# A change to a kernel

A Trainium2 kernel in raw Bass. Each change is traced through the code before it is run; then its result is given, and at the end why.

## The inputs

From the reference program:

~~~python
kernel_name = 'mk_recurrent_d1_jaxref_r4_831326'
_drawn_inputs = setup_inputs
def setup_inputs(seed: int=0):
    np.random.seed(seed)
    _w = jnp.asarray
    def _L0_attn_setup():
        import jax, jax.numpy as jnp
        import numpy as np
        from math import sqrt
        EMBED_DIM = 256
        NUM_HEADS = 16
        HEAD_DIM = EMBED_DIM // NUM_HEADS
        CAUSAL = True
        key = jax.random.key(seed)
        ks = jax.random.split(key, 5)
        B, S, E = (2, 512, EMBED_DIM)
        x = jax.random.normal(ks[0], (B, S, E), dtype=jnp.float32)
        scale = 1.0 / sqrt(E)
        Wq = jax.random.normal(ks[1], (E, E), dtype=jnp.float32) * scale
        Wk = jax.random.normal(ks[2], (E, E), dtype=jnp.float32) * scale
        Wv = jax.random.normal(ks[3], (E, E), dtype=jnp.float32) * scale
        Wo = jax.random.normal(ks[4], (E, E), dtype=jnp.float32) * scale
        return {'x': x, 'Wq': Wq, 'Wk': Wk, 'Wv': Wv, 'Wo': Wo}
    _L0_attn_in = _L0_attn_setup()
    def _L0_ffn_setup():
        import jax, jax.numpy as jnp
        import numpy as np
        DIM = 256
        HIDDEN = 768
        SCALE = 1.0 / 127.0
        def _dequant(w_int, dtype):
            return w_int.astype(dtype) * jnp.asarray(SCALE, dtype)
        key = jax.random.key(seed)
        k_x, k_g, k_u, k_d = jax.random.split(key, 4)
        x = jax.random.normal(k_x, (4, 512, DIM), dtype=jnp.float32)
        w_gate = jax.random.randint(k_g, (HIDDEN, DIM), -127, 128, dtype=jnp.int32)
        w_up = jax.random.randint(k_u, (HIDDEN, DIM), -127, 128, dtype=jnp.int32)
        w_down = jax.random.randint(k_d, (DIM, HIDDEN), -127, 128, dtype=jnp.int32)
        return {'x': x, 'w_gate': w_gate, 'w_up': w_up, 'w_down': w_down}
    _L0_ffn_in = _L0_ffn_setup()
    _d = {'L0_attn_x': _L0_attn_in['x'], 'L0_attn_Wq': _L0_attn_in['Wq'], 'L0_attn_Wk': _L0_attn_in['Wk'], 'L0_attn_Wv': _L0_attn_in['Wv'], 'L0_attn_Wo': _L0_attn_in['Wo'], 'L0_ffn_w_gate': _L0_ffn_in['w_gate'], 'L0_ffn_w_up': _L0_ffn_in['w_up'], 'L0_ffn_w_down': _L0_ffn_in['w_down']}
    _x0 = _d['L0_attn_x']
    _d['L0_attn_x'] = jax.random.normal(jax.random.fold_in(jax.random.key(seed), 1), (16, 512, 256), dtype=_x0.dtype)
    del _x0
    return _d
def setup_inputs(seed=0):
    import zlib
    import numpy as np
    out = dict(_drawn_inputs(seed))
    spreads = {}
    factors = {}
    for name, (base, spread) in spreads.items():
        noise = np.random.default_rng([zlib.crc32(name.encode()), seed]).standard_normal(out[name].shape)
        drawn = base * np.exp(spread * noise) if base else spread * noise
        out[name] = jnp.asarray(drawn.astype(out[name].dtype))
    for name, factor in factors.items():
        out[name] = (out[name] * factor).astype(out[name].dtype)
    return out
~~~

## The kernel

This version passes the check below.

~~~python
import concourse.bass as bass
from concourse import mybir
from contextlib import ExitStack
FP32, F32R, BF16, INT32 = mybir.dt.float32, mybir.dt.float32r, mybir.dt.bfloat16, mybir.dt.int32
ACT = mybir.ActivationFunctionType
ALU = mybir.AluOpType
AX = mybir.AxisListType
P = 128
B, S, E = 16, 512, 256
H = 16
D = E // H
F = 768
KT = E // P
FT = F // P
TT = S // P
PAIRS = H // 2
HALF = 2 * P
STACK = 64
MROW = 3
VW = D + 1
SCALE_W = 1.0 / 127.0
SCALE_S = 1.0 / D ** 0.5
EPS = 1e-5
MASKED = -3.0e38
COUNT = dict(
    f_gm=3, d_gm=3, f_tr=2, d_xm=1, f_qk=4, f_v=2, f_gg=FT, f_gu=FT, f_dn=2, f_op=2, f_mt=2, f_sm=22, f_st=20, f_pv=12,
    d_ln=3, d_rs=1, d_rc=2, d_xn=1, d_xh=2, d_xl=2, d_qh=4, d_ql=4, d_v=2, d_t=FT, d_a=FT, d_h=FT,
    d_hh=FT, d_hl=FT, d_t2=2, d_g=2, d_y=2, d_fin=2, d_nmh=2, d_nml=2, d_sm=22, d_ex=20,
    d_mk=20, d_ov=4, d_on=2, d_oh=2, d_ol=2)
MAXIMA = [(i, range(j, j + together)) for first in (0, PAIRS // 2) for i, together in ((0, 4), (1, 2), (2, 1), (3, 1))
          for j in range(first, first + PAIRS // 2, together)]
PIECES = [[(0, 0, 0)], [(1, 0, 0)], [(0, 3, 384), (0, 1, 0)], [(1, 3, 384), (1, 1, 0)], [(0, 2, 0), (1, 2, 256)]]
RELEASED = dict(gm="d_gm", tr="d_xl", qk="d_ql", v="d_v", gg="d_a", gu="d_h", dn="d_g", op="d_y", mt="d_nml", sm="d_sm", st="d_ex")
RING = 7
SLOTS = 5
SCORES = 20
def table(text):
    units = [u.split() for u in text.split(",")]
    return [(kind, int(ahead), int(k), tuple(int(c) for c in "".join(at))) for kind, ahead, k, *at in units]
HEAD = table("""
    la 0 0, lb 0 0, wt 0 0, tr 0 0 5, xr 0 0, ld 1 0, tr 0 1 3, wt 0 1, wt 0 2, qk 0 0 5, wt 0 3, qk 0 1 6, gg 0 0 3, la 1 0,
    gg 0 1 5, wt 0 4, gg 0 2 0, ls 0 0, qk 0 2 6, gu 0 0 5, sm 0 0 34, mk 0 0 34, ls 0 1, sm 0 1 56, mk 0 1 56, sm 0 2 01,
    mk 0 2 01, sm 0 3 34, mk 0 3 34, lt 1 0, qk 0 3 2, sm 0 4 56, mk 0 4 56, gu 0 1 0, lm 1 0, sm 0 5 12, sm 0 6 56, ld 2 0,
    mk 0 5 12, mk 0 6 56, gm 0 0 3, sm 0 7 01, mk 0 7 01, sm 0 8 56, sm 0 9 34, mk 0 8 56, ls 0 2, mk 0 9 34, sm 0 10 01,
    mk 0 10 01, wt 0 5, gm 0 1 2, hs 0 0, wt 0 6, ls 0 3, v 0 0 5, hs 0 1, rw 0 0, sm 0 11 34, mt 0 0 0, gg 0 3 6,
    mk 0 11 34, gu 0 2 2, gm 0 2 6, fl 0 0, sm 0 12 01, hs 0 2, mk 0 12 01, sm 0 13 34, mk 0 13 34, st 0 0 56, v 0 1 2,
    sm 0 14 56, st 0 1 01, lc 1 0, mk 0 14 56, st 0 2 34, st 0 3 56, sm 0 15 01, mk 0 15 01, st 0 4 34, pv 0 0, sm 0 16 01,
    st 0 5 56, pv 0 1, fl 0 1, lb 1 0, st 0 6 23, la 2 0, sm 0 17 45, if 0 0, mk 0 16 01, mk 0 17 45, gg 0 4 6, gu 0 3 0,
    gu 0 4 5, sm 0 18 34, sm 0 19 12, mk 0 18 34, mk 0 19 12, gg 0 5 0, gu 0 5 5, lx 1 0, dn 0 0 6, sm 0 20 45, hs 0 3,
    st 0 7 12, mk 0 20 45, qk 1 0 0, pv 0 2, st 0 8 23, sm 0 21 56, mk 0 21 56, qk 1 1 4, hs 0 4, ls 1 0, mt 0 1 0, v 1 0 5,
    ls 1 1, st 0 9 12, lm 2 0, pv 0 3, gg 1 0 0, gu 1 0 6, qk 1 2 5, st 0 10 12, st 0 11 34, pv 0 4, pv 0 5, st 0 12 56,
    sm 1 0 01, ls 1 2, hs 0 5, mk 1 0 01, sm 1 1 34, mk 1 1 34, qk 1 3 2, gg 1 1 1, sm 1 2 56, st 0 13 34, od 0 0, mk 1 2 56,
    dn 0 1 0, st 0 14 12, sm 1 3 56, sm 1 4 34, mk 1 3 56, mk 1 4 34, pv 0 6, pv 0 7, sm 1 5 56, hs 1 0, mk 1 5 56,
    st 0 15 12, ls 1 3, sm 1 6 34, mk 1 6 34, gu 1 1 0, sm 1 7 56, sm 1 8 34, mk 1 7 56, st 0 16 12, mk 1 8 34, gg 1 2 0,
    pv 0 8, sm 1 9 56, sm 1 10 12, mk 1 9 56, mk 1 10 12, gg 1 3 4, lc 2 0, v 1 1 0, sm 1 11 56, hs 1 1, mk 1 11 56,
    st 0 17 23, gu 1 2 0, gu 1 3 1, mt 1 0 2, st 0 18 34, sm 1 12 56, lt 2 0, mk 1 12 56, gg 1 4 0, sm 1 13 34, st 0 19 12,
    hs 1 2, sm 1 14 56, mk 1 13 34, lb 2 0, mk 1 14 56, pv 0 9, or 0 0, pv 0 10, sm 1 15 34, st 1 0 01, mk 1 15 34, gu 1 4 2,
    sm 1 16 01, st 1 1 34, st 1 2 56, mk 1 16 01, gg 1 5 2, ob 0 0, st 1 3 34, pv 0 11, sm 1 17 56, mk 1 17 56, zr 0 0,
    gu 1 5 0, sm 1 18 12, mk 1 18 12, on 0 0, lx 2 0, st 1 4 34, dn 1 0 6, hs 1 3, qk 2 0 1, os 0 0, ls 2 0, qk 2 1 4,
    sm 1 19 23, ls 2 1, mk 1 19 23, hs 1 4, sm 1 20 56, od 0 1, st 1 5 01, pv 1 0, pv 1 1, mk 1 20 56, st 1 6 01, pv 1 2,
    st 1 7 23, sm 1 21 45, mk 1 21 45, st 1 8 01, v 2 0 6, mt 1 1 2, gg 2 0 3, pv 1 3, sm 2 0 01, sm 2 1 45, or 0 1,
    mk 2 0 01, hs 1 5, ob 0 1, mk 2 1 45, st 1 9 23, qk 2 2 6, pv 1 4, st 1 10 23, st 1 11 45, on 0 1, sm 2 2 01, mk 2 2 01,
    pv 1 5, gu 2 0 6, st 1 12 01, st 1 13 34, os 0 1, od 1 0, pv 1 6, sm 2 3 01, mk 2 3 01, sm 2 4 56, mk 2 4 56, st 1 14 34,
    qk 2 3 2, ls 2 2, dn 1 1 3, sm 2 5 56, st 1 15 01, pv 1 7, or 1 0, mk 2 5 56, sm 2 6 34, ls 2 3, st 1 16 01, mk 2 6 34,
    op 0 0 2, sm 2 7 01, st 1 17 45, mk 2 7 01, op 0 1 6, sm 2 8 45, hs 2 0, sm 2 9 01, mk 2 8 45, st 1 18 23, pv 1 8,
    mk 2 9 01, sm 2 10 45, sm 2 11 23, xr 1 0, mk 2 10 45, mk 2 11 23, st 1 19 01, gg 2 1 6, mt 2 0 4, sm 2 12 01,
    mk 2 12 01, gu 2 1 5, v 2 1 3, sm 2 13 01, mk 2 13 01, sm 2 14 45, hs 2 1, mk 2 14 45, gg 2 2 6, pv 1 9, sm 2 15 01,
    mk 2 15 01, st 2 0 34, pv 1 10""")
PERIOD = table("""
    ld 2 0, on 0 0, zr 0 0, ob 0 0, pv 0 11, sm 1 16 45, lt 2 0, st 1 1 01, la 2 0, st 1 2 23, mk 1 16 45, lm 2 0, gg 1 3 6,
    os 0 0, lc 2 0, gu 1 2 1, gg 1 4 2, st 1 3 34, pv 1 0, st 1 4 56, sm 1 17 01, st 1 5 34, mk 1 17 01, od 0 1, gu 1 3 2,
    sm 1 18 56, mk 1 18 56, hs 1 2, sm 1 19 01, st 1 6 34, mk 1 19 01, lb 2 0, pv 1 1, pv 1 2, sm 1 20 23, mk 1 20 23,
    st 1 7 56, sm 1 21 01, mk 1 21 01, pv 1 3, st 1 8 23, or 0 1, st 1 9 45, ob 0 1, gg 1 5 6, lx 2 0, gu 1 4 0, gu 1 5 3,
    dn 1 0 1, hs 1 3, mt 1 1 5, qk 2 0 2, on 0 1, hs 1 4, gg 2 0 0, qk 2 1 6, gu 2 0 5, hs 1 5, gg 2 1 1, qk 2 2 0, ls 2 0,
    os 0 1, dn 1 1 6, gu 2 1 5, ls 2 1, st 1 10 12, st 1 11 34, pv 1 4, pv 1 5, sm 2 0 01, mk 2 0 01, ls 2 2, sm 2 1 56,
    st 1 12 34, mk 2 1 56, op 0 0 2, sm 2 2 34, sm 2 3 01, mk 2 2 34, mk 2 3 01, qk 2 3 6, ls 2 3, op 0 1 2, hs 2 0,
    sm 2 4 34, st 1 13 01, od 1 0, sm 2 5 56, mk 2 4 34, mk 2 5 56, v 2 0 2, sm 2 6 34, mk 2 6 34, st 1 14 01, sm 2 7 56,
    mk 2 7 56, pv 1 6, sm 2 8 34, mk 2 8 34, st 1 15 12, xr 1 0, sm 2 9 56, mk 2 9 56, pv 1 7, st 1 16 34, sm 2 10 01,
    mk 2 10 01, or 1 0, pv 1 8, sm 2 11 56, st 1 17 23, mk 2 11 56, mt 2 0 0, gg 2 2 1, sm 2 12 34, st 1 18 56, mk 2 12 34,
    hs 2 1, v 2 1 2, st 1 19 01, sm 2 13 56, mk 2 13 56, pv 1 9, sm 2 14 23, mk 2 14 23, sm 2 15 01, st 2 0 56, mk 2 15 01,
    pv 1 10""")
TAIL = table("""
    ob 0 0, st 1 1 23, sm 1 16 45, on 0 0, mk 1 16 45, st 1 2 01, pv 0 11, sm 1 17 56, od 0 1, mk 1 17 56, st 1 3 34,
    sm 1 18 12, mk 1 18 12, os 0 0, pv 1 0, st 1 4 56, st 1 5 01, sm 1 19 34, mk 1 19 34, gu 1 2 2, st 1 6 56, sm 1 20 01,
    mk 1 20 01, hs 1 2, pv 1 1, pv 1 2, sm 1 21 45, mk 1 21 45, st 1 7 01, st 1 8 23, or 0 1, pv 1 3, mt 1 1 4, st 1 9 56,
    dn 1 0 0, on 0 1, pv 1 4, ob 0 1, pv 1 5, st 1 10 34, st 1 11 56, gg 1 3 1, os 0 1, st 1 12 34, st 1 13 56, pv 1 6,
    od 1 0, or 1 0, st 1 14 01, st 1 15 34, gu 1 3 2, st 1 16 56, st 1 17 01, pv 1 7, st 1 18 34, pv 1 8, ob 1 0, op 0 0 6,
    st 1 19 34, on 1 0, pv 1 9, pv 1 10, pv 1 11, od 1 1, op 0 1 0, os 1 0, hs 1 3, gg 1 4 2, gu 1 4 3, or 1 1, gg 1 5 3,
    hs 1 4, ob 1 1, gu 1 5 0, hs 1 5, zr 0 0, os 1 1, xr 1 0, zr 1 0, on 1 1, dn 1 1 6, op 1 0 1, op 1 1 4""")
BRANCH = [kind for kind, *_ in HEAD].index("if")
def build(nc, x, xT, wqT, wkT, wvT, woT, wgT, wuT, wdT, out, scratch_o, scratch_r, scratch_m):
    with ExitStack() as ctx:
        def sb(name, shape, dt=FP32):
            return ctx.enter_context(nc.sbuf_tensor(name, shape, dt))
        def sem(name):
            return ctx.enter_context(nc.semaphore(name))
        W = {w: [sb(f"w{w}_{part}", [P, k, n]) for part in ("hi", "lo")]
             for w, k, n in (("k", KT, E), ("q", KT, E), ("v", KT, E), ("g", KT, F), ("u", KT, F), ("d", FT, E), ("o", KT, E))}
        XR = sb("x_again", [P, TT, E])
        XIN = sb("x_in", [P, TT, E])
        XTR = sb("x_transposed", [P, KT, S])
        ROWS = sb("mean_and_rstd", [P, S, 2])
        STATS = sb("stats", [P, TT, 6])
        MV = sb("mv", [P, TT, 2])
        VAR = sb("var", [P, TT])
        MINUS_HALF = sb("minus_half", [P, TT])
        XT = [sb(f"xt_{part}", [P, KT, S]) for part in ("hi", "lo")]
        QKP = [sb(f"qk_{part}", [P, 2, S]) for part in ("hi", "lo")]
        QS = [sb(f"q_stack{i}", [P, PAIRS, S]) for i in range(2)]
        KS = [sb(f"k_stack{i}", [P, PAIRS, S]) for i in range(2)]
        V = [sb(f"v{i}", [P, TT, H, VW]) for i in range(2)]
        MX = sb("row_max", [P, 2, P])
        NM = [sb(f"neg_max_{part}", [64, P]) for part in ("hi", "lo")]
        PR = sb("probs", [P, SLOTS, 2, 512])
        O = sb("o", [P, S])
        OC = sb("o_compact", [P, S])
        SUMS = sb("sums", [64, 64])
        RSUMS = sb("sum_reciprocals", [64, 64])
        RDEN = sb("o_reciprocals", [P, S])
        OT = [sb(f"o_{part}", [P, KT, S]) for part in ("hi", "lo")]
        T = sb("gated", [P, 3, 2 * HALF])
        HT = [sb(f"h_{part}", [P, FT, HALF]) for part in ("hi", "lo")]
        GATES = sb("gates", [P, 2, TT, E])
        LOW = sb("low_parts", [P, 4])
        LOWROW = GATES[0:1, 1, TT - 1, 0:P]
        LOW1 = sb("low_parts_all", [1, 1])
        FLAG = sb("no_low_parts", [1, 1], INT32)
        IDF = sb("identity", [P, P])
        PICK = sb("mask_rows_bf16", [P, 2, P], BF16)
        MASK = sb("causal_mask", [P, 4, 64], BF16)
        ZERO = sb("zeros", [P, 512], BF16)
        PS = ctx.enter_context(nc.psum_tensor("bank", [P, RING, 512], FP32))
        PVB = ctx.enter_context(nc.psum_tensor("values", [P, 512], FP32))
        sems = {name: sem(name) for name in COUNT}
        s_flag, s_lowrow, s_half = sem("s_flag"), sem("s_lowrow"), sem("s_half")
        s_first = [sem(f"s_first{t}") for t in range(TT)]
        s_const, s_fixed = sem("s_const"), sem("s_fixed")
        s_zeros, s_ones, s_kfill, s_qfill = sem("s_zeros"), sem("s_ones"), sem("s_kfill"), sem("s_qfill")
        s_w = {w: sem(f"s_w{w}") for w in W}
        c_wf, c_wh, c_wl = sem("c_wf"), sem("c_wh"), sem("c_wl")
        s_xr, s_sum, s_rst, s_xt, s_mr, s_bc = sem("s_xr"), sem("s_sum"), sem("s_rst"), sem("s_xt"), sem("s_mr"), sem("s_bc")
        s_x, s_out, s_zero, s_rows, s_ost = sem("s_x"), sem("s_out"), sem("s_zero"), sem("s_rows"), sem("s_ost")
        s_m = [sem(f"s_m{i}") for i in range(2)]
        s_stack = [sem(f"s_stack{i}") for i in range(4)]
        s_oc = [sem(f"s_oc{i}") for i in range(2)]
        def r(ap):
            return ap.bitcast(F32R)
        def both(banks):
            return PS[:, banks[0]:banks[1] + 1:banks[1] - banks[0], :]
        def nth(name, beta, k):
            return beta * COUNT[name] + k + 1
        def wait(e, s, value):
            if value > 0:
                e.wait_ge(s, value)
        def after(e, name, beta, k):
            wait(e, sems[name], nth(name, beta, k))
        def signal(ins, name):
            ins.then_inc(sems[name], 1)
        def parts_product(dst, lhs, rhs, start, stop, parts=((0, 0), (0, 1), (1, 0))):
            for j, (a, b) in enumerate(parts):
                last = nc.tensor.matmul(dst, r(lhs[a]), r(rhs[b]), start=start and j == 0,
                                        stop=stop and j == len(parts) - 1)
            return last
        def weights_split(e, beta, w):
            if beta == 0:
                wait(e, c_wl, ORDER.index(w) + 1)
        short = [False]
        def u_ld(en, e, beta, par, k, banks, prev):
            if en == "sp":
                if beta == 1:
                    after(e, "f_tr", 0, 1)
                after(e, "d_ln", beta - 1, 0)
                e.dma_start(XIN[:], x[beta].rearrange("(t p) e -> p t e" if beta == 0 else "(p t) e -> p t e", p=P)).then_inc(s_x, 16)
        def u_xr(en, e, beta, par, k, banks, prev):
            if en == "sp":
                wait(e, s_out, 32 * beta)
                e.dma_start(XR[:], x[beta].rearrange("(t p) e -> p t e", p=P)).then_inc(s_xr, 16)
        def u_la(en, e, beta, par, k, banks, prev):
            if en == "dve":
                if beta > 0:
                    wait(e, s_x, 16 * beta)
                for t in range(TT):
                    if beta == 0:
                        e.wait_ge(s_first[t], 16)
                    last = e.bn_stats(STATS[:, t, :], XIN[:, t, :])
                signal(last, "d_ln")
                after(e, "d_ln", beta, 0)
                wait(e, s_mr, 16 * (beta - 1))
                for t in range(TT):
                    last = e.bn_aggr(MV[:, t, :], STATS[:, t, :])
                signal(last, "d_ln")
                after(e, "d_ln", beta, 1)
                signal(e.tensor_scalar_add(VAR[:], MV[:, :, 1], EPS), "d_ln")
            elif en == "pool":
                after(e, "d_ln", beta, 2)
                wait(e, s_mr, 16 * (beta - 1))
                signal(e.tensor_tensor(MV[:, :, 1], VAR[:], MINUS_HALF[:], ALU.pow), "d_rs")
        def u_lm(en, e, beta, par, k, banks, prev):
            if en == "sp":
                after(e, "d_rs", beta, 0)
                e.dma_start(scratch_m.rearrange("(p t) j -> p t j", p=P), MV[:]).then_inc(s_mr, 16)
        def u_lc(en, e, beta, par, k, banks, prev):
            if en == "sp":
                wait(e, s_mr, 16 * beta)
                after(e, "d_xn", beta - 1, 0)
                e.dma_start(ROWS[:], scratch_m.rearrange("(o s) j -> o s j", o=1).to_broadcast([P, S, 2])).then_inc(s_bc, 16)
        def u_lt(en, e, beta, par, k, banks, prev):
            if en == "sp":
                after(e, "d_xl", beta - 1, 1)
                e.dma_start(XTR[:], xT[beta].rearrange("(k p) s -> p k s", p=P)).then_inc(s_xt, 16)
        def u_lb(en, e, beta, par, k, banks, prev):
            if beta == 0 and en == "dve":
                after(e, "d_rs", 0, 0)
                for t in range(TT):
                    last = e.tensor_scalar(XIN[:, t, :], XIN[:, t, :], MV[:, t, 0:1], MV[:, t, 1:2],
                                           ALU.subtract, ALU.mult)
                signal(last, "d_xn")
            elif beta > 0 and en == "pool":
                wait(e, s_xt, 16 * beta)
                wait(e, s_bc, 16 * beta)
                mean, rstd = [ROWS[:, :, j].rearrange("p (o s) -> p o s", o=1).to_broadcast([P, KT, S]) for j in range(2)]
                signal(e.tensor_tensor(XTR[:], XTR[:], mean, ALU.subtract), "d_xm")
                after(e, "d_xm", beta - 1, 0)
                signal(e.tensor_tensor(XTR[:], XTR[:], rstd, ALU.mult), "d_xn")
        def u_lx(en, e, beta, par, k, banks, prev):
            if en == "act":
                after(e, "d_xn", beta, 0)
                for name, last in (("f_qk", 3), ("f_v", 1), ("f_gg", FT - 1), ("f_gu", FT - 1)):
                    after(e, name, beta - 1, last)
                e.activation(r(XT[0][:]).rearrange("p k s -> p (k s)"), XTR[:].rearrange("p k s -> p (k s)"), ACT.Copy)\
                 .then_inc(sems["d_xh"], 2)
            elif en == "dve":
                after(e, "d_xh", beta, 1)
                e.tensor_tensor(r(XT[1][:]), XTR[:], XT[0][:], ALU.subtract).then_inc(sems["d_xl"], 2)
        def u_tr(en, e, beta, par, k, banks, prev):
            if en == "pe":
                after(e, "d_xn", beta, 0)
                prev(e)
                for t in range(TT):
                    last = e.transpose(PS[:, banks[0], t * P:(t + 1) * P], XIN[:, t, k * P:(k + 1) * P], IDF[:])
                signal(last, "f_tr")
            elif en == "act":
                after(e, "f_tr", beta, k)
                signal(e.activation(r(XT[0][:, k, :]), PS[:, banks[0], :], ACT.Copy), "d_xh")
            elif en == "dve":
                after(e, "d_xh", beta, k)
                signal(e.tensor_tensor(r(XT[1][:, k, :]), PS[:, banks[0], :], XT[0][:, k, :], ALU.subtract), "d_xl")
        def u_qk(en, e, beta, par, k, banks, prev):
            w, m = "kqkq"[k], k // 2
            if en == "pe":
                after(e, "d_xl", beta, 1)
                weights_split(e, beta, w)
                prev(e)
                for t in range(KT):
                    last = parts_product(PS[:, banks[0], :], [part[:, t, m * P:(m + 1) * P] for part in W[w]],
                                         [part[:, t, :] for part in XT], t == 0, t == KT - 1)
                signal(last, "f_qk")
            elif en == "act":
                after(e, "f_qk", beta, k)
                wait(e, s_stack[(k + 2) % 4], 48 * (beta + k // 2))
                signal(e.activation(r(QKP[0][:, k % 2, :]), PS[:, banks[0], :], ACT.Copy), "d_qh")
            elif en == "dve":
                after(e, "d_qh", beta, k)
                signal(e.tensor_tensor(r(QKP[1][:, k % 2, :]), PS[:, banks[0], :], QKP[0][:, k % 2, :], ALU.subtract), "d_ql")
        def u_ls(en, e, beta, par, k, banks, prev):
            if en == "sp":
                m = k // 2
                after(e, "d_ql", beta, k)
                half = slice(m * PAIRS // 2, (m + 1) * PAIRS // 2)
                if beta == 0:
                    e.wait_ge((s_kfill, s_qfill)[k % 2], m + 1)
                stack, order = ((KS[par], (0, 0, 1)), (QS[par], (0, 1, 0)))[k % 2]
                for n, part in enumerate(order):
                    e.dma_start(stack[n:P:4, half, :], QKP[part][:, k % 2, :]).then_inc(s_stack[k], 16)
        def u_v(en, e, beta, par, k, banks, prev):
            if en == "pe":
                after(e, "d_xl", beta, 1)
                weights_split(e, beta, "v")
                prev(e)
                for j in range(2):
                    t = 2 * k + j
                    for kt in range(KT):
                        last = parts_product(PS[:, banks[0], j * E:(j + 1) * E], [part[:, kt, t * P:(t + 1) * P] for part in XT],
                                             [part[:, kt, :] for part in W["v"]], kt == 0, kt == KT - 1)
                signal(last, "f_v")
            elif en == "act":
                after(e, "f_v", beta, k)
                if beta < 2:
                    e.wait_ge(s_const, 18)
                signal(e.activation(V[par][:, 2 * k:2 * k + 2, :, 0:D].rearrange("p t h d -> p (t h) d"),
                                    PS[:, banks[0], :].rearrange("p (h d) -> p h d", d=D), ACT.Copy), "d_v")
        def gate_or_up(e, w, beta, k, bank):
            half, pair = divmod(k, FT // 2)
            weights_split(e, beta, w)
            for i in range(2):
                f = 2 * pair + i
                for kt in range(KT):
                    last = parts_product(PS[:, bank, i * HALF:(i + 1) * HALF], [part[:, kt, f * P:(f + 1) * P] for part in W[w]],
                                         [part[:, kt, half * HALF:(half + 1) * HALF] for part in XT],
                                         kt == 0, kt == KT - 1, ((0, 0), (0, 1), (1, 0))[:2 if short[0] else 3])
            return last
        def u_gg(en, e, beta, par, k, banks, prev):
            slot = k % 3
            if en == "pe":
                if k == 0:
                    after(e, "d_xl", beta, 1)
                prev(e)
                signal(gate_or_up(e, "g", beta, k, banks[0]), "f_gg")
            elif en == "act":
                after(e, "f_gg", beta, k)
                after(e, "d_hl", beta, k - 3)
                signal(e.activation(T[:, slot, :], PS[:, banks[0], :], ACT.Tanh, scale=0.5 * SCALE_W), "d_t")
            elif en == "dve":
                after(e, "d_t", beta, k)
                signal(e.scalar_tensor_tensor(out=T[:, slot, :], in0=T[:, slot, :], scalar=1.0, in1=PS[:, banks[0], :],
                                              op0=ALU.add, op1=ALU.mult), "d_a")
        def u_gu(en, e, beta, par, k, banks, prev):
            slot = k % 3
            if en == "pe":
                if k == 0:
                    after(e, "d_xl", beta, 1)
                prev(e)
                signal(gate_or_up(e, "u", beta, k, banks[0]), "f_gu")
            elif en == "dve":
                after(e, "f_gu", beta, k)
                after(e, "d_a", beta, k)
                signal(e.scalar_tensor_tensor(out=T[:, slot, :], in0=PS[:, banks[0], :], scalar=0.5 * SCALE_W * SCALE_W,
                                              in1=T[:, slot, :], op0=ALU.mult, op1=ALU.mult), "d_h")
        def u_hs(en, e, beta, par, k, banks, prev):
            f, slot = 2 * (k % (FT // 2)), k % 3
            if en == "act":
                if k == FT // 2:
                    after(e, "f_dn", beta, 0)
                elif k == 0:
                    after(e, "f_dn", beta - 1, 1)
                after(e, "d_h", beta, k)
                signal(e.activation(r(HT[0][:, f:f + 2, :]).rearrange("p f s -> p (f s)"), T[:, slot, :], ACT.Copy), "d_hh")
            elif en == "pool":
                after(e, "d_hh", beta, k)
                signal(e.tensor_tensor(r(HT[1][:, f:f + 2, :]).rearrange("p f s -> p (f s)"), T[:, slot, :],
                                       HT[0][:, f:f + 2, :].rearrange("p f s -> p (f s)"), ALU.subtract), "d_hl")
        def gate(par, k):
            return GATES[:, par, 2 * k:2 * k + 2, :].rearrange("p t e -> p (t e)")
        def u_dn(en, e, beta, par, k, banks, prev):
            if en == "pe":
                after(e, "d_hl", beta, FT // 2 * (k + 1) - 1)
                weights_split(e, beta, "d")
                prev(e)
                for j in range(2):
                    for f in range(FT):
                        last = parts_product(PS[:, banks[0], j * E:(j + 1) * E], [part[:, f, j * P:(j + 1) * P] for part in HT],
                                             [part[:, f, :] for part in W["d"]], f == 0, f == FT - 1,
                                             ((0, 0), (1, 0), (0, 1))[:2 if short[0] else 3])
                signal(last, "f_dn")
            elif en == "act":
                after(e, "f_dn", beta, k)
                after(e, "d_fin", beta - 2, k)
                signal(e.activation(gate(par, k), PS[:, banks[0], :], ACT.Tanh, scale=0.5 * SCALE_W), "d_t2")
            elif en == "dve":
                after(e, "d_t2", beta, k)
                signal(e.scalar_tensor_tensor(out=gate(par, k), in0=gate(par, k), scalar=1.0, in1=PS[:, banks[0], :],
                                              op0=ALU.add, op1=ALU.mult), "d_g")
        def u_sm(en, e, beta, par, k, banks, prev):
            i, pairs = MAXIMA[k]
            keys, half = P * (i + 1), k // (len(MAXIMA) // 2)
            if en == "pe":
                if k % (len(MAXIMA) // 2) == 0:
                    for which in range(2):
                        wait(e, s_stack[2 * half + which], 48 * (beta + 1))
                    if half == 0 and beta == 1:
                        e.wait_ge(s_rows, 32)
                    elif half == 0 and beta > 1:
                        wait(e, s_zero, 16 * (beta - 1))
                prev(e)
                for j, pair in enumerate(pairs):
                    for parity, n in enumerate(banks):
                        low = 64 * parity
                        nc.tensor.matmul(PS[:, n, j * keys:(j + 1) * keys],
                                         r(QS[par][low:low + STACK, pair, i * P:(i + 1) * P]),
                                         r(KS[par][low:low + STACK, pair, 0:keys]), start=j == 0, stop=False,
                                         skip_group_check=True)
        def u_mk(en, e, beta, par, k, banks, prev):
            i, pairs = MAXIMA[k]
            keys, n, half = P * (i + 1), len(pairs), k // (len(MAXIMA) // 2)
            if en == "pe":
                for right in range(2):
                    for parity, m in enumerate(banks):
                        low = 64 * parity
                        scores = PS[:, m, 0:n * keys].rearrange("p (n t) -> p n t", n=n)
                        last = nc.tensor.matmul(scores[:, :, i * P + 64 * right:i * P + 64 * right + 64], PICK[low:low + 64, right, :],
                                                MASK[low:low + 64, 0:n, :], start=False, stop=right == 1, skip_group_check=True)
                signal(last, "f_sm")
            elif en == "dve":
                after(e, "f_sm", beta, k)
                if beta == 0:
                    e.wait_ge(s_const, 19)
                at = pairs[0] % (PAIRS // 2)
                rows = MX[:, half, 32 * half:32 * half + 32].rearrange("p (b n i) -> p b n i", b=2, i=TT)[:, :, at:at + n, i]
                scores = both(banks)[:, :, 0:n * keys].rearrange("p b (n t) -> p b n t", n=n)
                signal(e.tensor_reduce(rows, scores, axis=AX.X, op=ALU.max), "d_sm")
        def u_mt(en, e, beta, par, k, banks, prev):
            half = slice(32 * k, 32 * k + 32)
            if en == "pe":
                prev(e, ("sm", len(MAXIMA) // 2 * (k + 1) - 1))
                signal(e.transpose(PS[:, banks[0], 0:P], MX[:, k, :], IDF[:]), "f_mt")
            elif en == "act":
                after(e, "f_mt", beta, k)
                wait(e, s_m[k], 32 * beta)
                signal(e.activation(r(NM[0][half, :]), PS[half, banks[0], 0:P], ACT.Copy, scale=-1.0), "d_nmh")
            elif en == "dve":
                after(e, "d_nmh", beta, k)
                signal(e.scalar_tensor_tensor(out=r(NM[1][half, :]), in0=PS[half, banks[0], 0:P], scalar=-1.0, in1=NM[0][half, :],
                                              op0=ALU.mult, op1=ALU.subtract), "d_nml")
            elif en == "sp":
                after(e, "d_nml", beta, k)
                for part in range(2):
                    e.dma_start(QS[par][MROW + 32 * part:P:64, 4 * k:4 * k + 4, :].rearrange("o a (i s) -> o (a i) s", i=TT),
                                NM[part][half, :]).then_inc(s_m[k], 16)
        def u_zr(en, e, beta, par, k, banks, prev):
            if en == "sp":
                after(e, "f_st", beta, 19)
                e.dma_start(QS[par][MROW:P:32, :, :], QS[par][MROW + 4:P:32, :, :]).then_inc(s_zero, 16)
        def u_st(en, e, beta, par, k, banks, prev):
            g, kind = divmod(k, len(PIECES))
            if en == "pe":
                if k % 10 == 0:
                    wait(e, s_m[k // 10], 32 * (beta + 1))
                prev(e)
                for cp, j, at in PIECES[kind]:
                    for parity, n in enumerate(banks):
                        low, pair, w = 64 * parity, 2 * g + cp, S - j * P
                        last = nc.tensor.matmul(PS[:, n, at:at + w], r(KS[par][low:low + STACK, pair, j * P:(j + 1) * P]),
                                                r(QS[par][low:low + STACK, pair, j * P:S]), start=True, stop=True)
                signal(last, "f_st")
            elif en == "act":
                beta_before, k_before = divmod(SCORES * beta + k - SLOTS, SCORES)
                before, kind_before = divmod(k_before, len(PIECES))
                after(e, "f_pv", beta_before, 3 * before + kind_before // 2)
                after(e, "f_st", beta, k)
                signal(e.activation(PR[:, (SCORES * beta + k) % SLOTS, :, :], both(banks), ACT.Exp, scale=SCALE_S), "d_ex")
            elif en == "pool":
                after(e, "d_ex", beta, k)
                for starts in (((0, 2, 512),), ((0, 2, 512),), ((0, 2, 512), (384, 2, 512)),
                               ((0, 2, 512), (384, 2, 512)), ((0, 4, 256),))[kind]:
                    at, many, apart = starts
                    diag = PR[:, (SCORES * beta + k) % SLOTS, :, :].rearrange("p b s -> p (b s)").rearrange("p (m s) -> p m s", s=apart)[:, :, at:at + P]
                    last = e.affine_select(out=diag, in_=diag, compare_op=ALU.is_ge, fill=0.0, base=0,
                                           pattern=[[0, many], [1, P]], channel_multiplier=-1)
                signal(last, "d_mk")
        def u_pv(en, e, beta, par, k, banks, prev):
            g, part = divmod(k, 3)
            if en == "pe":
                if k == 0:
                    after(e, "d_v", beta, 1)
                if part == 0:
                    after(e, "d_ov", beta, g - 1)
                after(e, "d_mk", beta, 5 * g + (1, 3, 4)[part])
                for n in range((1, 2, 1)[part]):
                    for cp in range(2):
                        kind = (cp, 2 + cp, 4)[part]
                        j, at = ((0, 0), ((1, 0), (3, 384))[n], (2, 256 * cp))[part]
                        for parity in range(2):
                            c = 2 * cp + parity
                            last = nc.tensor.matmul(PVB[32 * c:32 * c + VW, j * P:S], V[par][:, j, 4 * g + c, :],
                                                    PR[:, (SCORES * beta + 5 * g + kind) % SLOTS, parity, at:at + S - j * P], start=part == 0, stop=part == 2)
                signal(last, "f_pv")
            elif en == "act" and part == 2:
                wait(e, s_ost, 16 * (4 * beta + g))
                after(e, "f_pv", beta, k)
                signal(e.activation(O[:], PVB[:], ACT.Copy), "d_ov")
            elif en == "sp" and part == 2:
                wait(e, s_oc[g // 2], 32 * beta)
                after(e, "d_ov", beta, g)
                e.dma_start(scratch_o[g * P:(g + 1) * P, :], O[:]).then_inc(s_ost, 16)
        def heads8(k):
            return scratch_o[k * 2 * P:(k + 1) * 2 * P, :].rearrange("(h r) s -> h r s", r=32)
        def u_od(en, e, beta, par, k, banks, prev):
            if en == "sp":
                wait(e, s_ost, 16 * (4 * beta + 2 * (k + 1)))
                after(e, "d_ol", beta, k - 1)
                e.dma_start(SUMS[:], heads8(k)[:, D, :].rearrange("h (a s) -> h a s", s=64)).then_inc(s_sum, 16)
                e.dma_start(OC[:], heads8(k)[:, 0:D, :]).then_inc(s_oc[k], 16)
        def u_or(en, e, beta, par, k, banks, prev):
            if en == "dve":
                wait(e, s_sum, 32 * beta + 16 * (k + 1))
                signal(e.reciprocal(RSUMS[:], SUMS[:]), "d_rc")
            elif en == "sp":
                after(e, "d_rc", beta, k)
                e.dma_start(scratch_r[k].rearrange("h (a s) -> (h a) s", s=64), RSUMS[:]).then_inc(s_rst, 16)
        def u_ob(en, e, beta, par, k, banks, prev):
            if en == "sp":
                wait(e, s_rst, 32 * beta + 16 * (k + 1))
                if beta == 0:
                    e.wait_ge(s_rows, 32)
                e.dma_start(RDEN[:], scratch_r[k].rearrange("h (o s) -> h o s", o=1).to_broadcast([8, D, S])).then_inc(s_oc[k], 16)
        def u_on(en, e, beta, par, k, banks, prev):
            if en == "pool":
                wait(e, s_oc[k], 32 * (beta + 1))
                signal(e.tensor_tensor(OC[:], OC[:], RDEN[:], ALU.mult), "d_on")
        def u_os(en, e, beta, par, k, banks, prev):
            if en == "act":
                if k == 0:
                    after(e, "f_op", beta - 1, 1)
                after(e, "d_on", beta, k)
                signal(e.activation(r(OT[0][:, k, :]), OC[:], ACT.Copy), "d_oh")
            elif en == "dve":
                after(e, "d_oh", beta, k)
                signal(e.tensor_tensor(r(OT[1][:, k, :]), OC[:], OT[0][:, k, :], ALU.subtract), "d_ol")
        def u_op(en, e, beta, par, k, banks, prev):
            halves = beta == B - 1 and k == 1
            def product(j):
                return PVB[:, 0:E] if halves and j == 1 else PS[:, banks[0], j * E:(j + 1) * E]
            if en == "pe":
                after(e, "d_ol", beta, 1)
                prev(e)
                for j in range(2):
                    t = 2 * k + j
                    for kt in range(KT):
                        last = parts_product(product(j), [part[:, kt, t * P:(t + 1) * P] for part in OT],
                                             [part[:, kt, :] for part in W["o"]], kt == 0, kt == KT - 1)
                    if halves and j == 0:
                        last.then_inc(s_half, 1)
                signal(last, "f_op")
            elif halves:
                for j in range(2):
                    t = 2 + j
                    if en == "dve":
                        after(e, "d_g", beta, 1)
                        if j == 0:
                            e.wait_ge(s_half, 1)
                        else:
                            after(e, "f_op", beta, 1)
                        wait(e, s_xr, 16 * B)
                        e.scalar_tensor_tensor(out=GATES[:, par, t, :], in0=product(j), scalar=0.5 * SCALE_W,
                                               in1=GATES[:, par, t, :], op0=ALU.mult, op1=ALU.mult).then_inc(s_half, 1)
                        e.wait_ge(s_half, 2 + 2 * j)
                        e.tensor_tensor(XR[:, t, :], GATES[:, par, t, :], XR[:, t, :], ALU.add).then_inc(s_half, 1)
                    elif en == "sp":
                        e.wait_ge(s_half, 3 + 2 * j)
                        e.dma_start(out[beta, t * P:(t + 1) * P, :], XR[:, t, :]).then_inc(s_out, 16)
            elif en == "dve":
                after(e, "d_g", beta, k)
                after(e, "f_op", beta, k)
                signal(e.scalar_tensor_tensor(out=gate(par, k), in0=PS[:, banks[0], :], scalar=0.5 * SCALE_W,
                                              in1=gate(par, k), op0=ALU.mult, op1=ALU.mult), "d_y")
            elif en == "pool":
                after(e, "d_y", beta, k)
                if k == 0:
                    wait(e, s_xr, 16 * (beta + 1))
                rows = XR[:, 2 * k:2 * k + 2, :].rearrange("p t e -> p (t e)")
                signal(e.tensor_tensor(rows, gate(par, k), rows, ALU.add), "d_fin")
            elif en == "sp":
                after(e, "d_fin", beta, k)
                e.dma_start(out[beta].rearrange("(t p) e -> p t e", p=P)[:, 2 * k:2 * k + 2, :],
                            XR[:, 2 * k:2 * k + 2, :]).then_inc(s_out, 16)
        def u_wt(en, e, beta, par, k, banks, prev):
            w, src, stage = WEIGHTS[k]
            if en == "act":
                if src.dtype == FP32:
                    e.wait_ge(s_w[w], 16)
                else:
                    e.wait_ge(c_wf, "gud".index(w) + 1)
                e.activation(r(W[w][0][:]).rearrange("p t n -> p (t n)"), stage, ACT.Copy).then_inc(c_wh, 1)
            elif en == "dve":
                if src.dtype == FP32:
                    e.wait_ge(s_w[w], 16)
                e.wait_ge(c_wh, k + 1)
                e.tensor_tensor(r(W[w][1][:]).rearrange("p t n -> p (t n)"), stage,
                                W[w][0][:].rearrange("p t n -> p (t n)"), ALU.subtract).then_inc(c_wl, 1)
            elif en == "pool" and src.dtype != FP32:
                e.wait_ge(s_w[w], 16)
                e.tensor_copy(stage, stage.bitcast(INT32)).then_inc(c_wf, 1)
        def u_rw(en, e, beta, par, k, banks, prev):
            if en == "sp":
                e.wait_ge(s_zeros, 1)
                e.wait_ge(s_ones, 1)
                e.dma_start(KS[1][MROW:P:4, :, :], RDEN[0:32, :].rearrange("p (o s) -> p o s", o=1).to_broadcast([32, PAIRS, S]))\
                 .then_inc(s_rows, 16)
                e.dma_start(QS[1][MROW:P:4, :, :].rearrange("p a (i s) -> p (a i) s", i=2),
                            ZERO[0:32, :].bitcast(FP32).rearrange("p (o s) -> p o s", o=1).to_broadcast([32, 2 * PAIRS, 256]))\
                 .then_inc(s_rows, 16)
        def u_if(en, e, beta, par, k, banks, prev):
            pass
        def u_gm(en, e, beta, par, k, banks, prev):
            if en == "pe":
                low = W["gud"[k]][1]
                weights_split(e, 0, "gud"[k])
                prev(e)
                blocks = [(t, a) for t in range(low.shape[1]) for a in range(0, low.shape[2], P)]
                for n, (t, a) in enumerate(blocks):
                    b = min(a, low.shape[2] - 2 * P)
                    last = nc.tensor.matmul(PS[:, banks[0], 0:2 * P], r(low[:, t, a:a + P]), r(low[:, t, b:b + 2 * P]),
                                            start=n == 0, stop=n == len(blocks) - 1)
                signal(last, "f_gm")
            elif en == "dve":
                after(e, "f_gm", beta, k)
                signal(e.tensor_reduce(LOW[:, k:k + 1], PS[:, banks[0], 0:2 * P], axis=AX.X, op=ALU.max,
                                       apply_absolute_value=True), "d_gm")
        def u_fl(en, e, beta, par, k, banks, prev):
            if en == "dve" and k == 0:
                after(e, "d_gm", 0, 2)
                e.tensor_reduce(LOW[:, 3:4], LOW[:, 0:3], axis=AX.X, op=ALU.max).then_inc(s_flag, 1)
            elif en == "sp" and k == 0:
                e.wait_ge(s_flag, 1)
                e.dma_start(LOWROW, LOW[:, 3:4]).then_inc(s_lowrow, 16)
            elif en == "dve":
                e.wait_ge(s_lowrow, 16)
                e.tensor_reduce(LOW1[:], LOWROW, axis=AX.X, op=ALU.max).then_inc(s_flag, 1)
                e.wait_ge(s_flag, 2)
                e.tensor_scalar(FLAG[:], LOW1[:], 0.0, None, ALU.is_le).then_inc(s_flag, 1)
        UNIT = dict(gm=u_gm, rw=u_rw, wt=u_wt, ld=u_ld, xr=u_xr, la=u_la, lm=u_lm, lc=u_lc, lt=u_lt, lb=u_lb, lx=u_lx, tr=u_tr, qk=u_qk, ls=u_ls, v=u_v, gg=u_gg, gu=u_gu, hs=u_hs,
                    fl=u_fl, dn=u_dn, sm=u_sm, mk=u_mk, mt=u_mt, zr=u_zr, st=u_st, pv=u_pv, od=u_od, ob=u_ob, on=u_on, os=u_os, op=u_op)
        UNIT["or"], UNIT["if"] = u_or, u_if
        def step(en, e, b, units, users):
            for kind, ahead, k, banks in units:
                def prev(e, *also, banks=banks, beta=b + ahead):
                    latest = {u[0]: u for u in sorted([users[n] for n in banks if n in users] + [(kind, beta, k) for kind, k in also])}
                    for last, last_beta, last_k in latest.values():
                        after(e, RELEASED[last], last_beta, last_k)
                UNIT[kind](en, e, b + ahead, (b + ahead) % 2, k, banks, prev)
                if kind in RELEASED:
                    users.update((n, (kind, b + ahead, k)) for n in banks)
        stage_p = PR[:].rearrange("p a b c -> p (a b c)")
        stage_g = GATES[:].rearrange("p a t e -> p (a t e)")
        WEIGHTS = [
            ("k", wkT, stage_p[:, 0:512]), ("q", wqT, stage_p[:, 512:1024]), ("g", wgT, stage_p[:, 1024:2560]),
            ("u", wuT, stage_p[:, 2560:4096]), ("v", wvT, stage_g[:, 1536:2048]), ("o", woT, OC[:]), ("d", wdT, stage_g[:, 0:1536])]
        ORDER = [w for w, *_ in WEIGHTS]
        def later_steps(en, e, users):
            step(en, e, 0, HEAD[BRANCH + 1:], users)
            for b in range(1, B - 2):
                step(en, e, b, PERIOD, users)
            step(en, e, B - 2, TAIL, users)
        def run(en, e):
            users = {}
            step(en, e, 0, HEAD[:BRANCH], users)
            if en != "pe":
                later_steps(en, e, users)
                return
            e.wait_ge(s_flag, 3)
            exact = e.value_load(FLAG[0:1, 0:1], min_val=0, max_val=1)
            with e.If(exact):
                short[0] = True
                later_steps(en, e, dict(users))
            with e.Else():
                short[0] = False
                later_steps(en, e, dict(users))
        block = ctx.enter_context(nc.Block())
        @block.gpsimd
        def _(e):
            e.memset(ZERO[:], 0.0).then_inc(s_zeros, 1)
            e.memset(RDEN[:], 1.0).then_inc(s_ones, 1)
            e.memset(IDF[:], 0.0).then_inc(s_const, 1)
            e.memset(PICK[:], 0.0).then_inc(s_const, 1)
            e.memset(MASK[:], 0.0).then_inc(s_const, 1)
            e.memset(MINUS_HALF[:], -0.5).then_inc(s_const, 1)
            e.wait_ge(s_const, 4)
            e.affine_select(out=IDF[:], in_=IDF[:], compare_op=ALU.not_equal, fill=1.0, base=0,
                            pattern=[[-1, P]], channel_multiplier=1).then_inc(s_const, 1)
            for low in (0, 64):
                e.wait_ge(s_const, 5 + low // 64 * 3)
                for side in range(2):
                    rows = PICK[:, side, 64 * side:64 * side + 63]
                    e.affine_select(out=rows, in_=rows, compare_op=ALU.not_equal, fill=1.0, base=-low,
                                    pattern=[[-1, 63]], channel_multiplier=1).then_inc(s_const, 1)
                all_masked = PICK[:, 1, 0:64]
                e.affine_select(out=all_masked, in_=all_masked, compare_op=ALU.not_equal, fill=1.0, base=-low - 63,
                                pattern=[[0, 64]], channel_multiplier=1).then_inc(s_const, 1)
            e.affine_select(out=MASK[:], in_=MASK[:], compare_op=ALU.is_ge, fill=MASKED, base=-64,
                            pattern=[[0, 4], [-1, 64]], channel_multiplier=1).then_inc(s_const, 1)
            e.wait_ge(s_const, 12)
            e.memset(MASK[0:64], 0.0).then_inc(s_const, 1)
            e.wait_ge(s_const, 13)
            e.affine_select(out=MASK[0:64], in_=MASK[0:64], compare_op=ALU.is_ge, fill=MASKED, base=0,
                            pattern=[[0, 4], [-1, 64]], channel_multiplier=1).then_inc(s_const, 1)
            for row in (63, 127):
                e.wait_ge(s_const, 14 + row // 127)
                e.affine_select(out=MASK[:], in_=MASK[:], compare_op=ALU.not_equal, fill=MASKED, base=-row,
                                pattern=[[0, 4], [0, 64]], channel_multiplier=1).then_inc(s_const, 1)
            for v in V:
                e.memset(v[:], 1.0).then_inc(s_const, 1)
            e.memset(MX[:], 0.0).then_inc(s_const, 1)
            run("pool", e)
        @block.sync
        def _(e):
            for t in range(TT):
                e.dma_start(XIN[:, t, :], x[0, t * P:(t + 1) * P, :]).then_inc(s_first[t], 16)
            for w, src, stage in WEIGHTS:
                dst = stage if src.dtype == FP32 else stage.bitcast(INT32)
                e.dma_start(dst.rearrange("p (t n) -> p t n", t=src.shape[0] // P),
                            src.rearrange("(t p) n -> p t n", p=P)).then_inc(s_w[w], 16)
            run("sp", e)
            e.wait_ge(s_out, 32 * B + 16)
            e.wait_ge(s_zero, 16 * B)
        @block.scalar
        def _(e):
            half = PAIRS // 2
            e.wait_ge(s_zeros, 1)
            zeros = ZERO[:].bitcast(FP32).rearrange("p (o s) -> p o s", o=1).to_broadcast([P, PAIRS, 256])
            for m in range(2):
                e.activation(r(QS[0][:, m * half:(m + 1) * half, :].rearrange("p a (i s) -> p (a i) s", i=2)), zeros, ACT.Copy)\
                 .then_inc(s_qfill, 1)
            e.wait_ge(s_ones, 1)
            e.wait_ge(s_kfill, 1)
            e.activation(r(KS[0][:, half:, :]), RDEN[:].rearrange("p (o s) -> p o s", o=1).to_broadcast([P, half, S]), ACT.Copy)\
             .then_inc(s_kfill, 1)
            run("act", e)
        @block.vector
        def _(e):
            e.memset(KS[0][:, 0:PAIRS // 2, :], 1.0).then_inc(s_kfill, 1)
            run("dve", e)
        @block.tensor
        def _(e):
            e.wait_ge(s_const, 16)
            e.wait_ge(s_zeros, 1)
            nc.tensor.matmul(PVB[:], ZERO[:, 0:P], ZERO[:], start=True, stop=True).then_inc(s_fixed, 1)
            run("pe", e)
_IN = [("x", "L0_attn_x"), ("xT", "L0_attn_x"), ("wqT", "L0_attn_Wq"), ("wkT", "L0_attn_Wk"), ("wvT", "L0_attn_Wv"), ("woT", "L0_attn_Wo"),
       ("wgT", "L0_ffn_w_gate"), ("wuT", "L0_ffn_w_up"), ("wdT", "L0_ffn_w_down")]
def kernel(**inputs):
    import numpy as np
    import concourse.bacc as bacc
    from concourse.bass_utils import run_bass_kernel_spmd
    nc = bacc.Bacc("TRN2", target_bir_lowering=False, num_devices=1, dynamic_dma_scratch_size=1024)
    arrays, args = {}, []
    for name, source in _IN:
        a = np.asarray(inputs[source])
        a = a if name == "x" else a.transpose(0, 2, 1) if name == "xT" else a.T
        if name in ("wqT", "wkT"):
            a = a.reshape(E, 2, PAIRS // 2, 2, D).transpose(0, 1, 3, 4, 2).reshape(E, E)
        a = np.ascontiguousarray(a)
        arrays[name] = a
        args.append(nc.dram_tensor(name, a.shape, mybir.dt.from_np(a.dtype), kind="ExternalInput").ap())
    out = nc.dram_tensor("out", [B, S, E], FP32, kind="ExternalOutput").ap()
    scratch_o = nc.dram_tensor("scratch_o", [H * 32, S], FP32).ap()
    scratch_m = nc.dram_tensor("scratch_m", [S, 2], FP32).ap()
    scratch_r = nc.dram_tensor("scratch_r", [KT, 8, S], FP32).ap()
    build(nc, *args, out, scratch_o, scratch_r, scratch_m)
    r = run_bass_kernel_spmd(nc, [arrays], core_ids=[0])
    return r.results[0]["out"]
~~~

## The check

Each version is built for the chip and then run in the instruction-level simulator with its race detector on. The run must end, and the outputs must be finite and agree with the reference within bounds. A version can fail by a data race, a semaphore race, a deadlock, NaN or inf, wrong values, a read of memory that it has not written, or a refusal by the build. The simulator fills memory that was never written with NaN and refuses most reads of bytes that still belong to an earlier tile. The race detector takes semaphore waits and drains, with what follows from them, as order. Queue order serves between TensorE's matmuls and transposes, except in the row-tile case below; on another engine it does not order a compute instruction's write after an earlier compute instruction's read, whatever the distance. It also counts as data races, when nothing orders them, two engines on one PSUM bank and 32-partition quadrant, reads included; two matmuls from different row tiles of one tiling mode into one bank and quadrant; and two Pool instructions in which different Q7 cores both read or both write the same 16 partitions, the cores being counted from each operand's start partition. A wait on an engine's compute instruction covers its earlier compute instructions. Most reads of SBUF or PSUM bytes last written under another tensor's name are refused, padding included.

## Change 1, to the kernel above

~~~diff
--- before.py
+++ after.py
@@ -22,6 +22,7 @@
 SCALE_S = 1.0 / D ** 0.5
 EPS = 1e-5
 MASKED = -3.0e38
+MASKED_BY_VECTOR = 2
 COUNT = dict(
     f_gm=3, d_gm=3, f_tr=2, d_xm=1, f_qk=4, f_v=2, f_gg=FT, f_gu=FT, f_dn=2, f_op=2, f_mt=2, f_sm=22, f_st=20, f_pv=12,
     d_ln=3, d_rs=1, d_rc=2, d_xn=1, d_xh=2, d_xl=2, d_qh=4, d_ql=4, d_v=2, d_t=FT, d_a=FT, d_h=FT,
@@ -129,12 +130,13 @@
         PICK = sb("mask_rows_bf16", [P, 2, P], BF16)
         MASK = sb("causal_mask", [P, 4, 64], BF16)
         ZERO = sb("zeros", [P, 512], BF16)
+        CAUSAL = sb("causal_rows", [P, S], BF16)
         PS = ctx.enter_context(nc.psum_tensor("bank", [P, RING, 512], FP32))
         PVB = ctx.enter_context(nc.psum_tensor("values", [P, 512], FP32))
         sems = {name: sem(name) for name in COUNT}
         s_flag, s_lowrow, s_half = sem("s_flag"), sem("s_lowrow"), sem("s_half")
         s_first = [sem(f"s_first{t}") for t in range(TT)]
-        s_const, s_fixed = sem("s_const"), sem("s_fixed")
+        s_const, s_fixed, s_causal = sem("s_const"), sem("s_fixed"), sem("s_causal")
         s_zeros, s_ones, s_kfill, s_qfill = sem("s_zeros"), sem("s_ones"), sem("s_kfill"), sem("s_qfill")
         s_w = {w: sem(f"s_w{w}") for w in W}
         c_wf, c_wh, c_wl = sem("c_wf"), sem("c_wh"), sem("c_wl")
@@ -372,17 +374,21 @@
                     elif half == 0 and beta > 1:
                         wait(e, s_zero, 16 * (beta - 1))
                 prev(e)
+                by_vector = i >= MASKED_BY_VECTOR
                 for j, pair in enumerate(pairs):
                     for parity, n in enumerate(banks):
                         low = 64 * parity
-                        nc.tensor.matmul(PS[:, n, j * keys:(j + 1) * keys],
-                                         r(QS[par][low:low + STACK, pair, i * P:(i + 1) * P]),
-                                         r(KS[par][low:low + STACK, pair, 0:keys]), start=j == 0, stop=False,
-                                         skip_group_check=True)
+                        last = nc.tensor.matmul(PS[:, n, j * keys:(j + 1) * keys],
+                                                r(QS[par][low:low + STACK, pair, i * P:(i + 1) * P]),
+                                                r(KS[par][low:low + STACK, pair, 0:keys]), start=j == 0, stop=by_vector,
+                                                skip_group_check=True)
+                if by_vector:
+                    signal(last, "f_sm")
         def u_mk(en, e, beta, par, k, banks, prev):
             i, pairs = MAXIMA[k]
             keys, n, half = P * (i + 1), len(pairs), k // (len(MAXIMA) // 2)
-            if en == "pe":
+            by_vector = i >= MASKED_BY_VECTOR
+            if en == "pe" and not by_vector:
                 for right in range(2):
                     for parity, m in enumerate(banks):
                         low = 64 * parity
@@ -395,6 +401,17 @@
                 if beta == 0:
                     e.wait_ge(s_const, 19)
                 at = pairs[0] % (PAIRS // 2)
+                if by_vector:
+                    if beta == 0:
+                        e.wait_ge(s_causal, 2)
+                    for parity, m in enumerate(banks):
+                        for j in range(n):
+                            scores = PS[:, m, j * keys:(j + 1) * keys]
+                            col = 32 * half + 16 * parity + TT * (at + j) + i
+                            last = e.tensor_tensor_reduce(out=scores, in0=scores, in1=CAUSAL[:, S - keys:S], scale=1.0, scalar=MASKED,
+                                                          op0=ALU.add, op1=ALU.max, accum_out=MX[:, half, col:col + 1])
+                    signal(last, "d_sm")
+                    return
                 rows = MX[:, half, 32 * half:32 * half + 32].rearrange("p (b n i) -> p b n i", b=2, i=TT)[:, :, at:at + n, i]
                 scores = both(banks)[:, :, 0:n * keys].rearrange("p b (n t) -> p b n t", n=n)
                 signal(e.tensor_reduce(rows, scores, axis=AX.X, op=ALU.max), "d_sm")
@@ -680,6 +697,10 @@
             for v in V:
                 e.memset(v[:], 1.0).then_inc(s_const, 1)
             e.memset(MX[:], 0.0).then_inc(s_const, 1)
+            e.memset(CAUSAL[:], 0.0).then_inc(s_causal, 1)
+            e.wait_ge(s_causal, 1)
+            e.affine_select(out=CAUSAL[:, S - P:S], in_=CAUSAL[:, S - P:S], compare_op=ALU.is_ge, fill=MASKED, base=0,
+                            pattern=[[-1, P]], channel_multiplier=1).then_inc(s_causal, 1)
             run("pool", e)
         @block.sync
         def _(e):
~~~

### Trace

1. Hunks in order.
 - `MASKED_BY_VECTOR = 2` is a constant.
 - `CAUSAL`, a [P, 512] bf16 SBUF tensor, is new.
 - `s_causal` is a new semaphore.
 - `u_sm`: for `i >= 2` the score matmuls close with `stop=True`, and the last one increments `f_sm`.
 - `u_mk` on PE: the mask matmuls, and their `f_sm` increment, remain only for `i < 2`.
 - `u_mk` on DVE: for `i >= 2`, per-bank `tensor_tensor_reduce` calls run in place on PSUM, with the maximum going to one `MX` column.
 - gpsimd: a memset and an `affine_select` build `CAUSAL`.

2. Space. `CAUSAL` adds 1024 bytes per partition, and the total is large, so bytes are summed.
 - Weights: 4×4096 + 2×12288 + 12288 = 53248.
 - `XR`, `XIN`, `XTR`, `ROWS`: 16384, giving 69632. Small statistics 160: 69792.
 - `XT` 8192, `QKP` 8192: 86176. `QS` and `KS` 65536: 151712. `V` 8704: 160416.
 - `MX` 1024, `NM` 1024, `PR` 20480: 182944. `O`, `OC` 4096, sums 512, `RDEN` 2048: 189600.
 - `OT` 8192, `T` 6144, `HT` 12288, `GATES` 8192: 224416. `LOW`, `LOW1`, `FLAG` 24: 224440.
 - `IDF`, `PICK`, `MASK` 1536, `ZERO` 1024: 227000. With `CAUSAL`: 228024.
 The Trainium skill page on SBUF gives 224 KiB = 229376 active bytes on this chip. With the kernel's 1024-byte DMA scratch, about 228,200 remain. Rounding the small tensors to 32 bytes adds about 104, giving 228128. It fits narrowly.

3. Contents of `CAUSAL`. The memset writes all 512 columns and raises `s_causal` to 1. The select waits for 1, then on columns 384..511 keeps 0 where p - t >= 0 and writes -3e38 elsewhere, raising it to 2. DVE waits for 2 at beta 0 before the first read, at k=3. The bytes are written under that name by one engine, in order.

4. Operands and values. For i=2, keys=384 and n=1. `CAUSAL[:, 128:512]` has zeros for 256 columns, then the triangle, which lines up with query tile 2. For i=3 all 512 columns are used. One tensor input is PSUM and the other SBUF, the output is fp32 PSUM, and the accumulator goes to SBUF; only one PSUM tensor input is present. The score plus -3e38 stays finite. The column formula `32*half + 16*parity + 4*(at+j) + i` equals the old `(b n i)` layout: half 1, parity 1, pair 5, i=2 gives 32+16+4+2 = 54. Values agree.

5. Bank release. `RELEASED["sm"]` is `d_sm`. In the new branch it is raised by the last `tensor_tensor_reduce`, which covers the earlier one, so the in-place write is finished before a later PE user of either bank. The two banks' score matmuls use row tiles at 0 and 64 but go to different banks. That closes.

6. Order of `f_sm` increments. The consumer waits `after(e, "f_sm", beta, k)`, value 22*beta + k + 1, so increments must come in k order. In each half, `MAXIMA` gives i=0 for one entry, i=1 for two, i=2 for four, i=3 for four. Hence k=0,1,2 and 11,12,13 signal at `mk`, while k=3..10 and 14..21 now signal at `sm`. Question: does any table place an `sm` of a vector-masked k before the `mk` of an earlier PE-masked k? The dangerous pairs are (2,3) and (13,14).
 - HEAD beta 0: `mk 0 2 01, sm 0 3 34`, and `mk 0 13 34` precedes `sm 0 14 56`. Good.
 - HEAD beta 1, first pair: `mk 1 2 56, dn 0 1 0, st 0 14 12, sm 1 3 56`. Good.
 - HEAD beta 1, second pair: `sm 1 13 34, st 0 19 12, hs 1 2, sm 1 14 56, mk 1 13 34, lb 2 0, mk 1 14 56`. Here the order is reversed.

7. Following that place by numbers. After `mk 1 12`, `f_sm` is 22+13 = 35. PE issues the scores of k=13 into banks 3 and 4 with no increment, then the scores of k=14 into banks 5 and 6, the last raising `f_sm` to 36. Only then come the four mask matmuls of `mk 1 13` into banks 3 and 4, whose last one raises it to 37. DVE at `mk 1 13` waits for 22+13+1 = 36, which the k=14 scores already satisfy. It then runs `tensor_reduce` over banks 3 and 4 while PE's mask matmuls write columns of those same banks and quadrants.

8. Can another wait restore the order? Between `mk 1 12` and `mk 1 13`, DVE has units for `gg 1 4`, whose PE work precedes, and none whose producer follows the mask matmuls on PE. `hs` has no DVE part, and `lb` with beta above 0 runs on Pool. The DVE branch of `u_mk` has only the `f_sm` wait at beta 1. PE does not wait on DVE before the masks either, since `u_mk` calls no `prev`. Nothing orders the read and the writes. The Trainium skill page on PSUM says TensorE against VectorE in one bank and quadrant raises a collision.

9. Other places. PERIOD holds `sm 2 2 34, sm 2 3 01, mk 2 2 34, mk 2 3 01`, the same reversal, repeated in every periodic step. The reverse pair (10 vector, 11 by PE) in `sm 2 10, sm 2 11, mk 2 10, mk 2 11` keeps the k order. All `f_sm` increments come from PE in program order, so no differing increments race with each other. If the read came before the masks, the maximum would merely include unmasked keys, which is a secondary effect.

10. Weighing. Space fits narrowly, and the operands and mask contents hold. The fault expected first is the unordered DVE read of banks 3 and 4 for beta 1, k=13, against PE's mask matmuls. It is present on every schedule because of the program order of the increments. No deadlock appears, since all counts are eventually reached. The forecast is a data race in PSUM.

Verdict before the run: it fails with a data race (chance of passing: 3 in 100).

### Result

The version failed with a data race.

~~~text
PsumBankConflict: PSUM bank conflict (core 0): DVE READ(bank) and the earlier PE WRITE(bank) both use PSUM bank 3, partitions 0-31, and nothing orders them: the earlier instruction is PE instruction #661 and engine DVE is only synchronized with PE instructions through #658.
Prior Instruction I-7821 :  PE Matmult out=[dt.float32@bank_set+1728:[[3584, 128], [256, 2], [1, 64]]] in=[dt.bfloat16@causal_mask_set:[[256, 64], [1, 128]], dt.bfloat16@mask_rows_bf16_set+128:[[256, 64], [1, 128]]] start_tensor_calc=False stop_tensor_calc=True tile_size=(64, 128) tile_position=(0, 0) 
Current Instruction I-5011 : DVE TensorReduce wait:S[f_sm]>=36 out=[dt.float32@row_max_set+169:[[256, 128], [16, 2], [4, 2]]] in=[dt.float32@bank_set+1536:[[3584, 128], [256, 4], [1, 256]]] op=AluOpType.max axis=AxisListType.X  update:S[d_sm]++1
~~~

## Trying a fix

Steps 6 and 7 found this: `S[f_sm]>=36` is `mk 1 13`'s wait, met by `sm 1 14`; prior offset 1728 = 3*512 + 128 + 64 is its right-hand mask in bank 3. Step 9's `PERIOD` reversal has the same slip. Swapping each adjacent pair restores count order.

~~~diff
--- before.py
+++ after.py
@@ -56,5 +56,5 @@
     pv 0 8, sm 1 9 56, sm 1 10 12, mk 1 9 56, mk 1 10 12, gg 1 3 4, lc 2 0, v 1 1 0, sm 1 11 56, hs 1 1, mk 1 11 56,
     st 0 17 23, gu 1 2 0, gu 1 3 1, mt 1 0 2, st 0 18 34, sm 1 12 56, lt 2 0, mk 1 12 56, gg 1 4 0, sm 1 13 34, st 0 19 12,
-    hs 1 2, sm 1 14 56, mk 1 13 34, lb 2 0, mk 1 14 56, pv 0 9, or 0 0, pv 0 10, sm 1 15 34, st 1 0 01, mk 1 15 34, gu 1 4 2,
+    hs 1 2, mk 1 13 34, sm 1 14 56, lb 2 0, mk 1 14 56, pv 0 9, or 0 0, pv 0 10, sm 1 15 34, st 1 0 01, mk 1 15 34, gu 1 4 2,
     sm 1 16 01, st 1 1 34, st 1 2 56, mk 1 16 01, gg 1 5 2, ob 0 0, st 1 3 34, pv 0 11, sm 1 17 56, mk 1 17 56, zr 0 0,
     gu 1 5 0, sm 1 18 12, mk 1 18 12, on 0 0, lx 2 0, st 1 4 34, dn 1 0 6, hs 1 3, qk 2 0 1, os 0 0, ls 2 0, qk 2 1 4,
@@ -75,5 +75,5 @@
     dn 1 0 1, hs 1 3, mt 1 1 5, qk 2 0 2, on 0 1, hs 1 4, gg 2 0 0, qk 2 1 6, gu 2 0 5, hs 1 5, gg 2 1 1, qk 2 2 0, ls 2 0,
     os 0 1, dn 1 1 6, gu 2 1 5, ls 2 1, st 1 10 12, st 1 11 34, pv 1 4, pv 1 5, sm 2 0 01, mk 2 0 01, ls 2 2, sm 2 1 56,
-    st 1 12 34, mk 2 1 56, op 0 0 2, sm 2 2 34, sm 2 3 01, mk 2 2 34, mk 2 3 01, qk 2 3 6, ls 2 3, op 0 1 2, hs 2 0,
+    st 1 12 34, mk 2 1 56, op 0 0 2, sm 2 2 34, mk 2 2 34, sm 2 3 01, mk 2 3 01, qk 2 3 6, ls 2 3, op 0 1 2, hs 2 0,
     sm 2 4 34, st 1 13 01, od 1 0, sm 2 5 56, mk 2 4 34, mk 2 5 56, v 2 0 2, sm 2 6 34, mk 2 6 34, st 1 14 01, sm 2 7 56,
     mk 2 7 56, pv 1 6, sm 2 8 34, mk 2 8 34, st 1 15 12, xr 1 0, sm 2 9 56, mk 2 9 56, pv 1 7, st 1 16 34, sm 2 10 01,
~~~

Every `f_sm` increment now comes in k order in `HEAD`, `PERIOD` and `TAIL`. DVE's order is unchanged because `sm` has no DVE part, and on PE the masks move only ahead of another bank pair's wait and scores, so no deadlock or space change arises. The remaining risk is a fault in the in-place `tensor_tensor_reduce` or its accumulator that the race hid; bank release by `d_sm` and the finite masked values speak against one. Chance of passing: 87 in 100.

The patched version passed the check.

The run confirms the patched version as a whole under the simulator (not run on a chip). It did not test the `HEAD` and `PERIOD` swaps singly. The patch cures the fault: in both places the masks, and their `f_sm` increment, now precede the next entry's scores. It keeps all of the change and gives up only the placing of those scores ahead of the masks. The tables show no third reversal to mend.

## Why change 1 failed

A wait by count, here `nth` = beta*22+k+1, names entry k only if the increments are issued in k order. The change gave one semaphore two issuing units: `u_sm` for `i >= MASKED_BY_VECTOR`, and `u_mk` for the rest. Before it, `u_mk` alone raised `f_sm`, and the tables list `mk` in k order, so an `sm` placed ahead of an earlier entry's `mk` was harmless.

A chip could be harmed (not run). The Trainium skill's PSUM page says a TensorE write against a VectorE read in one bank and quadrant raises a collision and can return wrong data. The reduce could also miss the mask.

The trace in hindsight. Steps 6 and 7 decided it. One supporting statement in step 8 is false: "PE does not wait on DVE before the masks either, since `u_mk` calls no `prev`". `sm 1 14 56` calls `prev`, and banks 5 and 6 were last used by `sm 1 12`, so PE waits there for `d_sm` of k=12 (22+12+1 = 35). That wait does not cover the k=13 reduce, so the finding stands. The 32-byte rounding in step 2 is a guess, but the build did go through, which settles the space doubt. The reversal in `PERIOD` that step 9 names is the same fault at a later place, which the failing run did not report.

To carry over. When some entries of a counted semaphore move their increment to an earlier unit, check every interleaving in the schedule tables for an increment of entry k+1 issued before that of entry k, because a wait by count cannot tell them apart.
